# A change to a kernel

A Trainium2 kernel in Tile for eight cores. Each change is traced through the code before it is run; then its result is given, and at the end why.

## The inputs

From the reference program:

~~~python
kernel_name = 'mk_adaln_d1_jaxref_r8_2fb08e'
~~~

The reference program's inputs, by name, type and shape, before any split over the cores:

~~~text
L0_attn_x: bfloat16 [8, 1024, 128]
L0_attn_enc_q: bfloat16 [8, 128, 16]
L0_attn_enc_v: bfloat16 [8, 128, 16]
L0_attn_metric_w1: bfloat16 [128, 64]
L0_attn_metric_b1: bfloat16 [64]
L0_attn_metric_w2: bfloat16 [64, 128]
L0_attn_metric_b2: bfloat16 [128]
L0_attn_base_metric: bfloat16 [8, 16]
L0_attn_hebb_U: bfloat16 [8, 16, 4]
L0_attn_hebb_V: bfloat16 [8, 4, 16]
L0_attn_decoder: bfloat16 [128, 128]
L0_ffn_Wr: bfloat16 [8, 128]
L0_ffn_A: bfloat16 [8, 64, 128]
L0_ffn_Bw: bfloat16 [8, 128, 64]
L0_c: bfloat16 [8, 128]
L0_wmod: bfloat16 [128, 768]
~~~

## The kernel

This version passes the check below. Parts that the changes do not touch are left out, as marked.

~~~python
from contextlib import ExitStack
import numpy as np
import concourse.bass as bass
from concourse import mybir
D = mybir.dt
A = mybir.AluOpType
F = mybir.ActivationFunctionType
X = mybir.AxisListType.X
NH, HD, T, DM = 8, 16, 1024, 128
BIG = 60000.0
SC = 0.25
CHUNKS = ((0, 1, 2), (3,))
def input_shard_spec():
    s = ("core_a", "core_b", "hbm")
    return {"L0_attn_x": (s, None, None), "L0_c": (s, None)}
def _tables():
    p = np.arange(128)
    cols, parts = {}, []
    off = 0
    def add(name, arr):
        nonlocal off
        arr = np.asarray(arr, dtype=np.float64)
        cols[name] = (off, arr.shape[1])
        parts.append(arr)
        off += arr.shape[1]
# ... lines 26 to 28 left out
    cur = np.where(c > i, BIG, 0.0)
    add("mask", np.tile(np.concatenate([prev, np.zeros((128, 32)), cur], 1), (1, 4)))
# ... lines 31 to 36 left out
    kk = np.arange(32)
# ... lines 38 to 40 left out
    sm = np.zeros((128, 8), np.float32)
# ... lines 42 to 46 left out
def _layers():
    for p in (1, 2, 4, 8, 16):
        k = p
        while k >= 1:
            yield p, k
            k //= 2
def kernel(tc, ins, outs):
    nc = tc.nc
    V, S, G, P = nc.vector, nc.scalar, nc.gpsimd, nc.tensor
    f16, f32, bf = D.float16, D.float32, D.bfloat16
    out = outs[0]
    big, cols, sm = _tables()
    NB = big.shape[1]
# ... lines 60 to 63 left out
    LNEXP = "natural_log_exp_and_others"
    with ExitStack() as es:
        sb = es.enter_context(tc.sbuf_pool(name="sb", bufs=1))
        pp = ExitStack()
        ps = pp.enter_context(tc.tile_pool(name="ps", bufs=8, space=bass.MemoryType.PSUM, reuse_waits="tile"))
        def bank(dt=f32, name="bk"):
            return ps.tile([128, 512 if dt == f32 else 1024], dt, name=name, tag="bk")
        def tl(shape, dt, name, **kw):
            return sb.tile(shape, dt, name=name, **kw)
# ... lines 73 to 80 left out
        cs = tl([128, 8], f32, "cs")
# ... lines 82 to 84 left out
        wmod = tl([128, 768], bf, "wmod")
# ... lines 86 to 114 left out
        def cst(name):
            o, n = cols[name]
            return cb[:, o:o + n]
        ident = ident_t[:]
        FT = tl([128, 8, 2, 4, 32], f16, "FT")
        LT = tl([128, 8, 2, 4, 32], f16, "LT")
        wvec = tl([128, 1], f16, "wvec")
        G.tensor_copy(wvec[:], cs[:, 3:4])
        ones1 = tl([1, 128], f16, "ones1")
        G.memset(ones1[:], 1.0)
        one32 = tl([1, 1], f32, "one32")
# ... lines 126 to 132 left out
        vp = tl([128, 32, NH, 32], f16, "vp")
# ... lines 134 to 137 left out
        scol = tl([128, 1], f16, "scol")
# ... lines 139 to 142 left out
        mcol = tl([128, 6], f32, "mcol")
# ... lines 144 to 153 left out
        x8 = xb[:].rearrange("p u k d -> p (u k) d")
# ... lines 155 to 181 left out
        qc = tl([128, T], f16, "qc")
# ... lines 183 to 237 left out
        ft = tl([128, 2, 64 + T], f16, "ft")
# ... lines 239 to 241 left out
        for j in range(2):
# ... lines 243 to 249 left out
            E_ = G if j == 0 else V
# ... lines 251 to 270 left out
        R = [16 * len(c) for c in CHUNKS]
        K = [tl([128, 96, R[c]], f16, f"K{c}") for c in range(2)]
        EE = [tl([128, 96, R[c]], f16, f"EE{c}") for c in range(2)]
        nbuf = [[tl([128, 64, R[c]], f16, f"n{c}{i}") for i in range(2)] for c in range(2)]
        tmp = [tl([128, 16, R[c]], f16, f"tmp{c}") for c in range(2)]
        def layer(c, li, rs, src, dst):
            p, k = LAY[li]
            s_, d_ = src[:, 0:64, rs], dst[:, 0:64, rs]
            if k == p:
                sv = s_.rearrange("p (b two k) r -> p b two k r", two=2, k=k)
                dv = d_.rearrange("p (b two k) r -> p b two k r", two=2, k=k)
                prs = [(sv[:, :, 0], sv[:, :, 1], dv[:, :, 0], dv[:, :, 1])]
            else:
                sv = s_.rearrange("p (b q) r -> p b q r", q=2 * p)
                dv = d_.rearrange("p (b q) r -> p b q r", q=2 * p)
                s2 = sv[:, :, k:2 * p - k, :].rearrange("p b (m two k) r -> p b m two k r", two=2, k=k)
                d2 = dv[:, :, k:2 * p - k, :].rearrange("p b (m two k) r -> p b m two k r", two=2, k=k)
                prs = [(s2[:, :, :, 0], s2[:, :, :, 1], d2[:, :, :, 0], d2[:, :, :, 1])]
            def fl(ap):
                if len(ap.shape) == 5:
                    return ap.rearrange("p b m k r -> p b m (k r)") if rs == slice(0, R[c]) else ap
                return ap.rearrange("p b k r -> p b (k r)") if rs == slice(0, R[c]) else ap
            if p == 2 * k:
                tv = tmp[c][:, 0:16, :].rearrange("p (b k) r -> p b (k r)", k=k)
                a_ = s2[:, :, 0, 0].rearrange("p b k r -> p b (k r)")
                b_ = s2[:, :, 0, 1].rearrange("p b k r -> p b (k r)")
                V.tensor_tensor(tv, a_, b_, A.min)
                V.tensor_tensor(b_, a_, b_, A.max)
                V.tensor_copy(a_, tv)
                return
            for a_, b_, x_, y_ in prs:
                V.tensor_tensor(fl(x_), fl(a_), fl(b_), A.min)
                V.tensor_tensor(fl(y_), fl(a_), fl(b_), A.max)
            if k != p:
                q = 2 * p
                n = 64 // q
                se = src[:, 0:64, :].rearrange("p (b two x) r -> p b two (x r)", two=2, x=p)
                de = dst[:, 0:64, :].rearrange("p (b two x) r -> p b two (x r)", two=2, x=p)
                Rr = R[c]
                V.tensor_copy(de[:, :, 0, 0:k * Rr], se[:, :, 0, 0:k * Rr])
                V.tensor_copy(de[:, :, 1, (p - k) * Rr:], se[:, :, 1, (p - k) * Rr:])
        LAY = list(_layers())
        def scores(c, ul):
            u = CHUNKS[c][ul]
            bks = [sbk[u, hq] if (u, hq) in sbk else bank(name="sp_") for hq in range(4)]
            for hq in range(4):
                if (u, hq) in sbk:
                    continue
                P.matmul(bks[hq][:, 0:384], lhsT=ident, rhs=cst("mask"), start=True, stop=False, skip_group_check=True)
            for t in range(2):
                for bpl in range(2):
                    for s in range(4):
                        for hq in range(4):
                            pr = slice(32 * hq, 32 * hq + 32)
                            g = 8 * u + 4 * bpl + s
                            o = 96 * (2 * t + bpl)
                            P.matmul(bks[hq][32 * s:32 * s + 32, o:o + 96], lhsT=lt[pr, t, 32 * g:32 * g + 32], rhs=ft[pr, t, 32 * g:32 * g + 96], start=False, stop=True, skip_group_check=True)
            rs = slice(16 * ul, 16 * ul + 16)
            kv = K[c][:, :, rs].rearrange("p c (t q b) -> p q t b c", t=2, q=4)
            for hq in range(4):
                src = bks[hq][:, 0:384].rearrange("p (t b c) -> p t b c", t=2, b=2)
                if hq < 3 or c == 1:
                    last = S.activation(kv[:, hq], src, F.Relu)
                else:
                    V.tensor_scalar(kv[:, hq], src, 0.0, None, A.max)
            V.tensor_tensor(K[c][:, 0:32, rs], K[c][:, 0:32, rs], K[c][:, 64:96, rs], A.min)
            if c == 0:
                layer(c, 0, rs, K[c], nbuf[c][0])
            return last
        def expo(c, ul):
            rs = slice(16 * ul, 16 * ul + 16)
            d = tl([128, 64, 16], f32, "dd", tag="dd", bufs=2)
            S.activation(d[:], K[c][:, 0:64, rs], F.Ln, bias=cs[:, 0:1], scale=1.0 / (SC * SC))
            S.activation(d[:], d[:], F.Exp, scale=0.5)
            S.activation(EE[c][:, 0:64, rs], d[:], F.Exp, scale=-1.0)
            G.tensor_tensor(EE[c][:, 64:96, rs], EE[c][:, 0:32, rs], cst("mc").unsqueeze(2).to_broadcast([128, 32, 16]), A.mult)
            G.tensor_tensor(EE[c][:, 0:32, rs], EE[c][:, 0:32, rs], EE[c][:, 64:96, rs], A.subtract)
        def network(c):
            Rr = R[c]
            cur = K[c]
            bi = 0
            for li, (p, k) in enumerate(LAY):
                if p == 2 * k:
                    layer(c, li, slice(0, Rr), cur, cur)
                    continue
                dst = nbuf[c][bi]
                bi ^= 1
                if not (li == 0 and c == 0):
                    layer(c, li, slice(0, Rr), cur, dst)
                cur = dst
            f0 = nbuf[c][bi]
            V.tensor_tensor(f0[:, 0:32, :], cur[:, 0:32, :], cur[:, 32:64, :][:, ::-1, :], A.min)
            V.tensor_tensor(f0[:, 32:48, :], f0[:, 0:16, :], f0[:, 16:32, :], A.max)
            V.tensor_tensor(f0[:, 48:56, :], f0[:, 32:40, :], f0[:, 40:48, :], A.max)
            thr = tl([128, Rr], f16, f"thr{c}")
            V.tensor_reduce(thr[:], f0[:, 48:56, :].rearrange("p c r -> p r c"), X, A.max)
            M = cur
            V.tensor_tensor(M[:], K[c][:, 0:64, :], thr[:].unsqueeze(1).to_broadcast([128, 64, Rr]), A.is_le)
            if c == 0:
                cge = tl([128, 8], f32, "cge")
                V.tensor_reduce(cge[:], M[:, :, 0:16:2].rearrange("p c r -> p r c"), X, A.add)
                eq = tl([128, 8], f32, "eq")
                V.tensor_tensor(eq[:], K[c][:, 32, 0:16:2], thr[:, 0:16:2], A.is_equal)
                V.scalar_tensor_tensor(eq[:], cge[:], -32.0, eq[:], A.add, A.mult)
                V.tensor_tensor(M[:, 32, 0:16:2], M[:, 32, 0:16:2], eq[:], A.subtract)
            W = tl([128, 96, Rr], f16, f"W{c}")
            ws = 16 if c == 0 else 8
            for ul in range(Rr // ws):
                rs = slice(ws * ul, ws * ul + ws)
                V.tensor_tensor(W[:, 0:64, rs], M[:, :, rs], EE[c][:, 0:64, rs], A.mult)
                V.tensor_tensor(W[:, 64:96, rs], M[:, 0:32, rs], EE[c][:, 64:96, rs], A.mult)
            return W
# ... lines 383 to 389 left out
        for g in range(0, 32, 8):
            G.memset(vp[:, g:g + 8].rearrange("p b h e -> p (b h e)").bitcast(f32), 0.0)
        mrow = bank(name="mrow")
        sbc = scol[:, 0:1].to_broadcast([128, 128])
        P.matmul(mrow[:, 0:128], lhsT=sbc, rhs=wmod[:, 256:384], start=True, stop=True)
        P.matmul(mrow[:, 128:256], lhsT=sbc, rhs=wmod[:, 640:768], start=True, stop=True)
        grow = tl([128, 256], f32, "grow")
        gab = tl([128, 256], f32, "gab")
        S.activation(gab[:], mrow[:, 0:256], F.Abs)
        S.activation(grow[:], mrow[:, 0:256], F.Copy)
        G.tensor_scalar(gab[:], gab[:], 0.25, None, A.max)
        G.tensor_scalar(grow[:], grow[:], 0.0, 2.0, A.is_ge, A.mult)
        G.tensor_scalar(grow[:], grow[:], -1.0, None, A.add)
        G.tensor_tensor(grow[:], grow[:], gab[:], A.mult)
        ga_r, gb_r = grow[:, 0:128], grow[:, 128:256]
        decg = tl([128, 128], f16, "decg")
# ... lines 406 to 409 left out
        decp = tl([128, 128], f16, "decp")
        S.activation(decp[:], decg[:], F.Identity, bias=dsum[:])
        xc = tl([128, 8, 128], f16, "xc")
        for k in range(8):
            G.tensor_scalar(xc[:, k, :], x8[:, k, :], mv[:, k, 0:1], None, A.subtract)
        for ul in range(3):
# ... lines 416 to 421 left out
        for gq in range(8):
# ... lines 423 to 426 left out
            vv = vp[0:96, 4 * gq:4 * gq + 4].rearrange("p b (a two) e -> p b a two e", two=2)
            pvv = pv[0:96, :].rearrange("p (b a two e) -> p b a two e", b=4, two=2, e=16)
            for h2 in range(2):
                S.activation(vv[:, :, :, h2, 16 * h2:16 * h2 + 16], pvv[:, :, :, h2, :], F.Relu)
        expo(1, 0)
        gt = tl([128, T], f16, "gt")
# ... lines 433 to 443 left out
        G.tensor_tensor(hm[:], hm0[:].unsqueeze(1).to_broadcast([128, 8, 16]), cst("hblk").rearrange("p (h e) -> p h e", h=8), A.mult)
        for j in range(2):
            sl = slice(512 * j, 512 * j + 512)
            qs = tl([128, 512], bf, "qs", bufs=2)
            G.tensor_tensor(qs[:], qc[:, sl], qc[:, sl], A.mult)
            nq = bank(name="nq")
            P.matmul(nq[:], lhsT=cst("hblk"), rhs=qs[:], start=True, stop=True)
            hh = bank(name="hh")
            P.matmul(hh[:], lhsT=hm[:].rearrange("p h e -> p (h e)"), rhs=qc[:, sl], start=True, stop=True)
            ln = tl([128, 512], f32, "ln", bufs=2)
            S.activation(ln[:], nq[:], F.Ln, bias=cs[:, 2:3])
            gg = tl([128, 512], f32, "gg", bufs=2)
            G.tensor_scalar(gg[:], ln[:], float(np.log(0.04)), 0.1, A.is_gt, A.mult)
            S.activation(ln[:], ln[:], F.Exp, scale=-0.5)
            hs = tl([128, 512], f32, "hs", bufs=2)
            S.activation(hs[:], hh[:], F.Copy)
            G.tensor_tensor(gg[:], ln[:], gg[:], A.mult)
            G.tensor_tensor(gt[:, sl], gg[:], hs[:], A.mult)
        at = tl([128, 4, 128], f16, "at")
        bt = tl([128, 4, 128], f16, "bt")
# ... lines 464 to 468 left out
        G.tensor_tensor(bt[:], bt[:], gb_r.unsqueeze(1).to_broadcast([128, 4, 128]), A.mult)
# ... lines 470 to 473 left out
        cps = tl([128, 130], f16, "cps")
        G.tensor_scalar(cps[:, 0:128], cst("cent"), cb1, None, A.mult)
        G.tensor_copy(cps[:, 128:129], mcol[:, 3:4])
        ap_ = tl([128, 4, 130], f16, "ap_")
# ... lines 478 to 481 left out
        idg = tl([128, 128], f16, "idg")
        G.tensor_tensor(idg[:], ident, gb_r, A.mult)
# ... lines 484 to 513 left out
        l1 = tl([1, 8], f32, "l1")
        S.activation(l1[:], lg[0:1, 0:8], F.Copy, scale=rs0[:])
        G.tensor_tensor(l1[:], l1[:], sbwr[:], A.add)
        m8 = tl([1, 8], f32, "m8")
        V.max(m8[:], l1[:])
        msk = tl([1, 8], f32, "msk")
        G.tensor_scalar(msk[:], l1[:], m8[:, 1:2], None, A.is_ge)
        ls = tl([1, 8], f32, "ls")
        G.tensor_scalar(ls[:], l1[:], m8[:, 0:1], None, A.subtract)
        S.activation(ls[:], ls[:], F.Exp)
        ex = tl([1, 8], f32, "ex")
        G.tensor_tensor(ex[:], ls[:], msk[:], A.mult)
        sm1 = tl([1, 1], f32, "sm1")
        ej = tl([1, 8], f32, "ej")
        S.activation(ej[:], ex[:], F.Copy, accum_out=sm1[:])
        S.activation(sm1[:], sm1[:], F.Ln)
        S.activation(sm1[:], sm1[:], F.Exp, scale=-1.0)
        gv = tl([1, 8, 64], f32, "gv")
        S.activation(gv[:], ex[:].unsqueeze(2).to_broadcast([1, 8, 64]), F.Copy, scale=sm1[:])
        gp = bank(name="gp")
        g2 = gv[:].rearrange("o (j e) r -> o j (e r)", j=4)
        for j in range(4):
            P.matmul(gp[:, j:j + 1], lhsT=g2[:, j, :], rhs=one32[:], start=True, stop=True)
        gc = tl([128, 4], f32, "gc")
        S.activation(gc[:], gp[:, 0:4], F.Copy)
        btg = tl([128, 4, 128], f16, "btg")
        for j in range(4):
            S.activation(btg[:, j, :], bt[:, j, :], F.Copy, scale=gc[:, j:j + 1])
        m2p = bank(name="m2p")
        for j in range(4):
            P.matmul(m2p[:, 0:128], lhsT=ap_[:, j, 0:128], rhs=btg[:, j, :], start=(j == 0), stop=False)
        P.matmul(m2p[:, 0:128], lhsT=cps[:, 0:128], rhs=idg[:], start=False, stop=True)
        k2p = bank(name="k2p")
        for j in range(4):
            P.matmul(k2p[0:1, 0:128], lhsT=ap_[:, j, 128:129], rhs=btg[:, j, :], start=(j == 0), stop=False)
        P.matmul(k2p[0:1, 0:128], lhsT=cps[:, 128:129], rhs=idg[:], start=False, stop=True)
        m2c = tl([128, 128], f16, "m2c")
        k2 = tl([1, 128], f16, "k2")
        S.activation(m2c[:], m2p[:, 0:128], F.Copy)
        S.activation(k2[:], k2p[0:1, 0:128], F.Copy)
        P.matmul(k2p[:, 128:256], lhsT=ones1[:], rhs=k2[:], start=True, stop=True)
        k2b = tl([128, 128], f16, "k2b")
        S.activation(k2b[:], k2p[:, 128:256], F.Copy)
        xk = tl([128, 8, 128], f16, "xk")
        for j in range(2):
            G.tensor_tensor(xk[:, 4 * j:4 * j + 4, :], x8[:, 4 * j:4 * j + 4, :], k2b[:].unsqueeze(1).to_broadcast([128, 4, 128]), A.add)
        late.close()
        pp.close()
        ps2 = es.enter_context(tc.tile_pool(name="ps2", bufs=1, space=bass.MemoryType.PSUM, reuse_waits="tile"))
        def bank2(tag, dt=f32, bufs=1, name=None):
            return ps2.tile([128, 512 if dt == f32 else 1024], dt, name=name or tag, tag=tag, bufs=bufs)
        oT = tl([128, T], f16, "oT")
        ob = tl([128, 4, 2, 128], bf, "ob")
        def finish(c, ul, W):
            u = CHUNKS[c][ul]
            tsl = slice(256 * u, 256 * u + 256)
            fast = c == 1
            wt = tl([96, 16, 128], f16, "wt", bufs=2)
            for g in range(2):
                tp = bank2("wtp", f16, bufs=2)
                for r in range(8):
                    P.transpose(tp[0:96, 128 * r:128 * r + 128], W[:, :, 16 * ul + 8 * g + r], ident)
                src = tp[0:96, :].rearrange("p (r t) -> p r t", r=8)
                if fast and g == 0:
                    V.tensor_copy(wt[:, 8 * g:8 * g + 8, :], src)
                else:
                    S.activation(wt[:, 8 * g:8 * g + 8, :], src, F.Copy)
            dc = bank2("dc")
            dn, cx = dc[:, 0:256], dc[:, 256:512]
            for h in range(NH):
                hp, h2 = h // 2, h % 2
                P.matmul(dn[32 * hp:32 * hp + 32, 0:256], lhsT=cst("onesd")[0:96, 32 * h2:32 * h2 + 32], rhs=wt[:, 2 * h:2 * h + 2, :].rearrange("p r t -> p (r t)"), start=(h2 == 0), stop=(h2 == 1))
# ... lines 586 to 596 left out
            t1 = tl([128, 256], f16, "t1", bufs=2)
            V.tensor_tensor(t1[:], cx, rc[:], A.mult)
            E_ = V if fast else G
            E_.tensor_tensor(t1[:], t1[:], gt[:, tsl], A.add)
            E_.tensor_tensor(oT[:, tsl], t1[:], qc[:, tsl], A.mult)
            xtp = bank2("xtp")
            P.matmul(xtp[:, 0:256], lhsT=decp[:], rhs=oT[:, tsl], start=True, stop=False, skip_group_check=True)
            for k in range(2):
                P.matmul(xtp[:, k:256:2], lhsT=xc[:, 2 * u + k, :], rhs=ident, start=False, stop=True, skip_group_check=True)
            x1T = tl([128, 256], f16, "x1T", bufs=2)
            x1s = tl([128, 256], bf, "x1s", bufs=2)
            S.activation(x1s[:], xtp[:, 0:256], F.Square)
            if fast:
                V.tensor_copy(x1T[:], xtp[:, 0:256])
            else:
                S.activation(x1T[:], xtp[:, 0:256], F.Copy)
# ... lines 613 to 616 left out
            S.activation(rs[:], yp[:, 256:258], F.Ln, bias=cs[:, 1:2], scale=1.0 / 128)
            S.activation(rs[:], rs[:], F.Exp, scale=-0.5)
            x1p = bank2("x1p")
            for k in range(2):
                o = slice(128 * k, 128 * k + 128)
                P.matmul(x1p[:, o], lhsT=oT[:, 256 * u + k:256 * u + 256:2], rhs=decg[:], start=True, stop=False)
                P.matmul(x1p[:, o], lhsT=ident, rhs=xk[:, 2 * u + k, :], start=False, stop=True)
            for k in range(2):
                P.matmul(yp[:, 128 * k:128 * k + 128], lhsT=x1T[:, k:256:2], rhs=m2c[:], start=True, stop=True)
            ys = tl([128, 2, 128], f32, "ys", bufs=2)
            if fast:
                S.activation(ys[:], x1p[:, 0:256].rearrange("p (k d) -> p k d", k=2), F.Copy)
                for k in range(2):
                    V.scalar_tensor_tensor(ob[:, u, k, :], yp[:, 128 * k:128 * k + 128], rs[:, k:k + 1], ys[:, k, :], A.mult, A.add)
                return
            for k in range(2):
                S.activation(ys[:, k, :], yp[:, 128 * k:128 * k + 128], F.Copy, scale=rs[:, k:k + 1])
            V.tensor_tensor(ob[:, u].rearrange("p k d -> p (k d)"), ys[:].rearrange("p k d -> p (k d)"), x1p[:, 0:256], A.add)
        W0 = network(0)
        for ul in range(3):
            finish(0, ul, W0)
        W1 = network(1)
        finish(1, 0, W1)
        evA = tl([128, 8, 768], bf, "evA")
        evB = tl([128, 8, 256], bf, "evB")
        with tc.collective(replica_groups=[list(range(8))], shared_outs=[evA[:], evB[:]], sems=2) as cc:
            ra, rb = cc.sems
            cc.remote_dma_broadcast_einops(evA[:], ob[:, 0:3].rearrange("p u k d -> p (u k d)"), remote_sem=ra, repeat="R p f -> S p R f")
            cc.wait_inc(ra, 16, acquire=[evA[:]])
            cc.remote_dma_broadcast_einops(evB[:], ob[:, 3].rearrange("p k d -> p (k d)"), remote_sem=rb, repeat="R p f -> S p R f")
            cc.wait_inc(rb, 16, acquire=[evB[:]])
        for r in range(8):
            nc.sync.dma_start(out=out[r, 0:768, :].rearrange("(u p k) d -> p u (k d)", p=128, k=2), in_=evA[:, r, :].rearrange("p (u f) -> p u f", u=3))
        oB = out[:, 768:1024, :].rearrange("r (p k) d -> p r (k d)", k=2)
        nc.sync.dma_start(out=oB[:, 0:4], in_=evB[:, 0:4, :])
        nc.scalar.dma_start(out=oB[:, 4:8], in_=evB[:, 4:8, :])
~~~

## The check

Each version is built for the chip and then run in the instruction-level simulator with its race detector on. The run must end, and the outputs must be finite and agree with the reference within bounds. A version can fail by a data race, a semaphore race, a deadlock, NaN or inf, wrong values, a read of memory that it has not written, or a refusal by the build. The simulator fills memory that was never written with NaN and refuses most reads of bytes that still belong to an earlier tile. Tile gives a tile its slot at its first write; tiles of one tag take their slots in the order in which the code first writes them, while other ready work may be reordered; a deadlock over slots is found when the kernel is built.

## Change 1, to the kernel above

~~~diff
--- before.py
+++ after.py
@@ -34,11 +34,15 @@
     od[:, 48:64] = 1.0
     add("onesd", od)
     add("hblk", (p[:, None] // 16 == p[None, :] // 16).astype(float))
+    e8 = np.zeros((128, 128))
+    e8[0:8] = np.arange(8)[:, None] == p[None, :] // 16
+    add("e8", e8)
     kk = np.arange(32)
     add("m32", (p[:, None] // 16 == kk[None, :] // 4).astype(float))
     add("cent", np.eye(128) - 1.0 / 128)
     big = np.concatenate(parts, 1).astype(np.float16)
-    sm = np.zeros((128, 8), np.float32)
+    sm = np.zeros((128, 16), np.float32)
+    sm[:, 8:16] = p[:, None] // 16 == np.arange(8)[None, :]
     sm[:, 0] = 1e-8
     sm[:, 1] = 1e-5
     sm[:, 2] = 1e-18
@@ -78,7 +82,7 @@
         S.preload_act_table_set(LNEXP)
         ccol = tl([128, 1], bf, "ccol")
         nc.sync.dma_start(out=ccol[:], in_=c_d[:, :].rearrange("a d -> d a"))
-        cs = tl([128, 8], f32, "cs")
+        cs = tl([128, 16], f32, "cs")
         nc.sync.dma_start(out=cs[:], in_=sm_d[:, :])
         ident_t = tl([128, 128], f16, "ident")
         nc.sync.dma_start(out=ident_t[:], in_=id_d[:, :])
@@ -235,6 +239,8 @@
             S.activation(ua[:], ua[:], F.Ln, scale=SC * SC)
             srow = tl([128, 128], f16, "srow")
             srow_ins = S.activation(srow[:], ua[:], F.Exp, scale=0.5)
+        for g in range(0, 32, 8):
+            G.memset(vp[:, g:g + 8].rearrange("p b h e -> p (b h e)").bitcast(f32), 0.0)
         ft = tl([128, 2, 64 + T], f16, "ft")
         lt = tl([128, 2, T], f16, "lt")
         sq = tl([128, 8, 8, 16], f32, "sq")
@@ -273,7 +279,18 @@
         EE = [tl([128, 96, R[c]], f16, f"EE{c}") for c in range(2)]
         nbuf = [[tl([128, 64, R[c]], f16, f"n{c}{i}") for i in range(2)] for c in range(2)]
         tmp = [tl([128, 16, R[c]], f16, f"tmp{c}") for c in range(2)]
-        def layer(c, li, rs, src, dst):
+        def layer(c, li, rs, src, dst, defer=False):
+            ops = []
+            def tt(o, a, b, op):
+                ops.append(lambda: V.tensor_tensor(o, a, b, op))
+            def cp(o, a):
+                ops.append(lambda: V.tensor_copy(o, a))
+            emit_layer(c, li, rs, src, dst, tt, cp)
+            if not defer:
+                for f in ops:
+                    f()
+            return ops
+        def emit_layer(c, li, rs, src, dst, tt, cp):
             p, k = LAY[li]
             s_, d_ = src[:, 0:64, rs], dst[:, 0:64, rs]
             if k == p:
@@ -294,22 +311,24 @@
                 tv = tmp[c][:, 0:16, :].rearrange("p (b k) r -> p b (k r)", k=k)
                 a_ = s2[:, :, 0, 0].rearrange("p b k r -> p b (k r)")
                 b_ = s2[:, :, 0, 1].rearrange("p b k r -> p b (k r)")
-                V.tensor_tensor(tv, a_, b_, A.min)
-                V.tensor_tensor(b_, a_, b_, A.max)
-                V.tensor_copy(a_, tv)
+                tt(tv, a_, b_, A.min)
+                tt(b_, a_, b_, A.max)
+                cp(a_, tv)
                 return
             for a_, b_, x_, y_ in prs:
-                V.tensor_tensor(fl(x_), fl(a_), fl(b_), A.min)
-                V.tensor_tensor(fl(y_), fl(a_), fl(b_), A.max)
+                tt(fl(x_), fl(a_), fl(b_), A.min)
+                tt(fl(y_), fl(a_), fl(b_), A.max)
             if k != p:
                 q = 2 * p
                 n = 64 // q
                 se = src[:, 0:64, :].rearrange("p (b two x) r -> p b two (x r)", two=2, x=p)
                 de = dst[:, 0:64, :].rearrange("p (b two x) r -> p b two (x r)", two=2, x=p)
                 Rr = R[c]
-                V.tensor_copy(de[:, :, 0, 0:k * Rr], se[:, :, 0, 0:k * Rr])
-                V.tensor_copy(de[:, :, 1, (p - k) * Rr:], se[:, :, 1, (p - k) * Rr:])
+                cp(de[:, :, 0, 0:k * Rr], se[:, :, 0, 0:k * Rr])
+                cp(de[:, :, 1, (p - k) * Rr:], se[:, :, 1, (p - k) * Rr:])
         LAY = list(_layers())
+        def kmin(c, rs):
+            V.tensor_tensor(K[c][:, 0:32, rs], K[c][:, 0:32, rs], K[c][:, 64:96, rs], A.min)
         def scores(c, ul):
             u = CHUNKS[c][ul]
             bks = [sbk[u, hq] if (u, hq) in sbk else bank(name="sp_") for hq in range(4)]
@@ -333,8 +352,8 @@
                     last = S.activation(kv[:, hq], src, F.Relu)
                 else:
                     V.tensor_scalar(kv[:, hq], src, 0.0, None, A.max)
-            V.tensor_tensor(K[c][:, 0:32, rs], K[c][:, 0:32, rs], K[c][:, 64:96, rs], A.min)
             if c == 0:
+                kmin(c, rs)
                 layer(c, 0, rs, K[c], nbuf[c][0])
             return last
         def expo(c, ul):
@@ -345,41 +364,6 @@
             S.activation(EE[c][:, 0:64, rs], d[:], F.Exp, scale=-1.0)
             G.tensor_tensor(EE[c][:, 64:96, rs], EE[c][:, 0:32, rs], cst("mc").unsqueeze(2).to_broadcast([128, 32, 16]), A.mult)
             G.tensor_tensor(EE[c][:, 0:32, rs], EE[c][:, 0:32, rs], EE[c][:, 64:96, rs], A.subtract)
-        def network(c):
-            Rr = R[c]
-            cur = K[c]
-            bi = 0
-            for li, (p, k) in enumerate(LAY):
-                if p == 2 * k:
-                    layer(c, li, slice(0, Rr), cur, cur)
-                    continue
-                dst = nbuf[c][bi]
-                bi ^= 1
-                if not (li == 0 and c == 0):
-                    layer(c, li, slice(0, Rr), cur, dst)
-                cur = dst
-            f0 = nbuf[c][bi]
-            V.tensor_tensor(f0[:, 0:32, :], cur[:, 0:32, :], cur[:, 32:64, :][:, ::-1, :], A.min)
-            V.tensor_tensor(f0[:, 32:48, :], f0[:, 0:16, :], f0[:, 16:32, :], A.max)
-            V.tensor_tensor(f0[:, 48:56, :], f0[:, 32:40, :], f0[:, 40:48, :], A.max)
-            thr = tl([128, Rr], f16, f"thr{c}")
-            V.tensor_reduce(thr[:], f0[:, 48:56, :].rearrange("p c r -> p r c"), X, A.max)
-            M = cur
-            V.tensor_tensor(M[:], K[c][:, 0:64, :], thr[:].unsqueeze(1).to_broadcast([128, 64, Rr]), A.is_le)
-            if c == 0:
-                cge = tl([128, 8], f32, "cge")
-                V.tensor_reduce(cge[:], M[:, :, 0:16:2].rearrange("p c r -> p r c"), X, A.add)
-                eq = tl([128, 8], f32, "eq")
-                V.tensor_tensor(eq[:], K[c][:, 32, 0:16:2], thr[:, 0:16:2], A.is_equal)
-                V.scalar_tensor_tensor(eq[:], cge[:], -32.0, eq[:], A.add, A.mult)
-                V.tensor_tensor(M[:, 32, 0:16:2], M[:, 32, 0:16:2], eq[:], A.subtract)
-            W = tl([128, 96, Rr], f16, f"W{c}")
-            ws = 16 if c == 0 else 8
-            for ul in range(Rr // ws):
-                rs = slice(ws * ul, ws * ul + ws)
-                V.tensor_tensor(W[:, 0:64, rs], M[:, :, rs], EE[c][:, 0:64, rs], A.mult)
-                V.tensor_tensor(W[:, 64:96, rs], M[:, 0:32, rs], EE[c][:, 64:96, rs], A.mult)
-            return W
         with tc.issue_after(srow_ins.ins):
             for ul in range(3):
                 last = scores(0, ul)
@@ -387,20 +371,20 @@
             late = es.enter_context(ExitStack())
             late.enter_context(tc.issue_after(last.ins))
         late.enter_context(tc.issue_after(gpad.ins))
-        for g in range(0, 32, 8):
-            G.memset(vp[:, g:g + 8].rearrange("p b h e -> p (b h e)").bitcast(f32), 0.0)
+        g2 = mcol[:, 2:6:3]
+        gsg = tl([128, 2], f32, "gsg")
+        gab = tl([128, 2], f32, "gab")
+        gcol = tl([128, 2], f16, "gcol")
+        S.activation(gab[:], g2, F.Abs)
+        G.tensor_scalar(gab[:], gab[:], 0.25, None, A.max)
+        G.tensor_scalar(gsg[:], g2, 0.0, 2.0, A.is_ge, A.mult)
+        G.tensor_scalar(gsg[:], gsg[:], -1.0, None, A.add)
+        G.tensor_tensor(gcol[:], gsg[:], gab[:], A.mult)
         mrow = bank(name="mrow")
-        sbc = scol[:, 0:1].to_broadcast([128, 128])
-        P.matmul(mrow[:, 0:128], lhsT=sbc, rhs=wmod[:, 256:384], start=True, stop=True)
-        P.matmul(mrow[:, 128:256], lhsT=sbc, rhs=wmod[:, 640:768], start=True, stop=True)
+        for j in range(2):
+            P.matmul(mrow[:, 128 * j:128 * j + 128], lhsT=gcol[:, j:j + 1].to_broadcast([128, 128]), rhs=ident, start=True, stop=True)
         grow = tl([128, 256], f32, "grow")
-        gab = tl([128, 256], f32, "gab")
-        S.activation(gab[:], mrow[:, 0:256], F.Abs)
         S.activation(grow[:], mrow[:, 0:256], F.Copy)
-        G.tensor_scalar(gab[:], gab[:], 0.25, None, A.max)
-        G.tensor_scalar(grow[:], grow[:], 0.0, 2.0, A.is_ge, A.mult)
-        G.tensor_scalar(grow[:], grow[:], -1.0, None, A.add)
-        G.tensor_tensor(grow[:], grow[:], gab[:], A.mult)
         ga_r, gb_r = grow[:, 0:128], grow[:, 128:256]
         decg = tl([128, 128], f16, "decg")
         G.tensor_tensor(decg[:], dec[:], ga_r, A.mult)
@@ -424,11 +408,8 @@
             for b in range(4):
                 g = 4 * gq + b
                 P.matmul(pv[0:96, 128 * b:128 * b + 128], lhsT=hT[:, 32 * g:32 * g + 96], rhs=wvf, start=True, stop=True)
-            vv = vp[0:96, 4 * gq:4 * gq + 4].rearrange("p b (a two) e -> p b a two e", two=2)
-            pvv = pv[0:96, :].rearrange("p (b a two e) -> p b a two e", b=4, two=2, e=16)
-            for h2 in range(2):
-                S.activation(vv[:, :, :, h2, 16 * h2:16 * h2 + 16], pvv[:, :, :, h2, :], F.Relu)
-        expo(1, 0)
+            vv = vp[0:96, 4 * gq:4 * gq + 4].rearrange("p b (a two) (x e) -> p (b a) (two x) e", two=2, x=2)[:, :, 0:4:3, :]
+            S.activation(vv, pv[0:96, :].rearrange("p (ba two e) -> p ba two e", two=2, e=16), F.Relu)
         gt = tl([128, T], f16, "gt")
         ub = tl([128, 8, 4], f16, "ub")
         G.tensor_tensor(ub[:], hu[:].unsqueeze(1).to_broadcast([128, 8, 4]), cst("m32").rearrange("p (h k) -> p h k", h=8), A.mult)
@@ -442,23 +423,36 @@
         S.activation(hm0[:], hp_[:, 0:16], F.Copy)
         hm = tl([128, 8, 16], f16, "hm")
         G.tensor_tensor(hm[:], hm0[:].unsqueeze(1).to_broadcast([128, 8, 16]), cst("hblk").rearrange("p (h e) -> p h e", h=8), A.mult)
+        qs = tl([128, T], f32, "qs")
+        nqt = bank(name="nqt")
+        for j in range(2):
+            S.activation(qs[:, 512 * j:512 * j + 512], qc[:, 512 * j:512 * j + 512], F.Square)
+        for b in range(8):
+            P.matmul(nqt[:, 8 * b:8 * b + 8], lhsT=qs[:, 128 * b:128 * b + 128], rhs=cs[:, 8:16], start=True, stop=True)
+        nqs = tl([128, 64], f32, "nqs")
+        S.activation(nqs[:], nqt[:, 0:64], F.Copy)
+        rqe = tl([128, 64], f32, "rqe")
+        S.activation(rqe[:], nqt[:, 0:64], F.Ln, bias=cs[:, 2:3])
+        S.activation(rqe[:], rqe[:], F.Exp, scale=-0.5)
+        G.tensor_scalar(nqs[:], nqs[:], 0.04, 0.1, A.is_gt, A.mult)
+        rqt = tl([128, 64], f16, "rqt")
+        G.tensor_tensor(rqt[:], rqe[:], nqs[:], A.mult)
+        rqp = bank(f16, name="rqp")
+        for b in range(8):
+            P.transpose(rqp[0:8, 128 * b:128 * b + 128], rqt[:, 8 * b:8 * b + 8], ident)
+        rqT = tl([8, T], f16, "rqT")
+        S.activation(rqT[:], rqp[0:8, :], F.Copy)
         for j in range(2):
             sl = slice(512 * j, 512 * j + 512)
-            qs = tl([128, 512], bf, "qs", bufs=2)
-            G.tensor_tensor(qs[:], qc[:, sl], qc[:, sl], A.mult)
-            nq = bank(name="nq")
-            P.matmul(nq[:], lhsT=cst("hblk"), rhs=qs[:], start=True, stop=True)
             hh = bank(name="hh")
             P.matmul(hh[:], lhsT=hm[:].rearrange("p h e -> p (h e)"), rhs=qc[:, sl], start=True, stop=True)
-            ln = tl([128, 512], f32, "ln", bufs=2)
-            S.activation(ln[:], nq[:], F.Ln, bias=cs[:, 2:3])
-            gg = tl([128, 512], f32, "gg", bufs=2)
-            G.tensor_scalar(gg[:], ln[:], float(np.log(0.04)), 0.1, A.is_gt, A.mult)
-            S.activation(ln[:], ln[:], F.Exp, scale=-0.5)
-            hs = tl([128, 512], f32, "hs", bufs=2)
+            hs = tl([128, 512], f16, "hs", bufs=2)
             S.activation(hs[:], hh[:], F.Copy)
-            G.tensor_tensor(gg[:], ln[:], gg[:], A.mult)
-            G.tensor_tensor(gt[:, sl], gg[:], hs[:], A.mult)
+            rb = bank(name="rb")
+            P.matmul(rb[:], lhsT=cst("e8")[0:8, :], rhs=rqT[:, sl], start=True, stop=True)
+            rs_ = tl([128, 512], f16, "rs_", bufs=2)
+            S.activation(rs_[:], rb[:], F.Copy)
+            G.tensor_tensor(gt[:, sl], rs_[:], hs[:], A.mult)
         at = tl([128, 4, 128], f16, "at")
         bt = tl([128, 4, 128], f16, "bt")
         pb = bank(name="pb")
@@ -466,7 +460,6 @@
         for j in range(4):
             P.matmul(pb[:, 128 * j:128 * j + 128], lhsT=fbv[:, j, :], rhs=ident, start=True, stop=True)
         S.activation(bt[:], pb[:].rearrange("p (j d) -> p j d", j=4), F.Copy)
-        G.tensor_tensor(bt[:], bt[:], gb_r.unsqueeze(1).to_broadcast([128, 4, 128]), A.mult)
         pa = bank(name="pa")
         for j in range(4):
             P.matmul(pa[:, 128 * j:128 * j + 128], lhsT=fa[:, j, :], rhs=ident, start=True, stop=True)
@@ -479,8 +472,6 @@
             pj = bank(name="pj")
             P.matmul(pj[:, 0:129], lhsT=at[:, j, :], rhs=cps[:, 0:129], start=True, stop=True)
             S.activation(ap_[:, j, 0:129], pj[:, 0:129], F.Copy)
-        idg = tl([128, 128], f16, "idg")
-        G.tensor_tensor(idg[:], ident, gb_r, A.mult)
         wrt_p = bank(name="wrt_p")
         P.matmul(wrt_p[:, 0:8], lhsT=wr[:], rhs=ident[0:8, 0:8], start=True, stop=True)
         wrt = tl([128, 8], f16, "wrt")
@@ -514,75 +505,121 @@
         l1 = tl([1, 8], f32, "l1")
         S.activation(l1[:], lg[0:1, 0:8], F.Copy, scale=rs0[:])
         G.tensor_tensor(l1[:], l1[:], sbwr[:], A.add)
-        m8 = tl([1, 8], f32, "m8")
-        V.max(m8[:], l1[:])
-        msk = tl([1, 8], f32, "msk")
-        G.tensor_scalar(msk[:], l1[:], m8[:, 1:2], None, A.is_ge)
-        ls = tl([1, 8], f32, "ls")
-        G.tensor_scalar(ls[:], l1[:], m8[:, 0:1], None, A.subtract)
-        S.activation(ls[:], ls[:], F.Exp)
-        ex = tl([1, 8], f32, "ex")
-        G.tensor_tensor(ex[:], ls[:], msk[:], A.mult)
-        sm1 = tl([1, 1], f32, "sm1")
-        ej = tl([1, 8], f32, "ej")
-        S.activation(ej[:], ex[:], F.Copy, accum_out=sm1[:])
-        S.activation(sm1[:], sm1[:], F.Ln)
-        S.activation(sm1[:], sm1[:], F.Exp, scale=-1.0)
-        gv = tl([1, 8, 64], f32, "gv")
-        S.activation(gv[:], ex[:].unsqueeze(2).to_broadcast([1, 8, 64]), F.Copy, scale=sm1[:])
-        gp = bank(name="gp")
-        g2 = gv[:].rearrange("o (j e) r -> o j (e r)", j=4)
-        for j in range(4):
-            P.matmul(gp[:, j:j + 1], lhsT=g2[:, j, :], rhs=one32[:], start=True, stop=True)
-        gc = tl([128, 4], f32, "gc")
-        S.activation(gc[:], gp[:, 0:4], F.Copy)
-        btg = tl([128, 4, 128], f16, "btg")
-        for j in range(4):
-            S.activation(btg[:, j, :], bt[:, j, :], F.Copy, scale=gc[:, j:j + 1])
-        m2p = bank(name="m2p")
-        for j in range(4):
-            P.matmul(m2p[:, 0:128], lhsT=ap_[:, j, 0:128], rhs=btg[:, j, :], start=(j == 0), stop=False)
-        P.matmul(m2p[:, 0:128], lhsT=cps[:, 0:128], rhs=idg[:], start=False, stop=True)
-        k2p = bank(name="k2p")
-        for j in range(4):
-            P.matmul(k2p[0:1, 0:128], lhsT=ap_[:, j, 128:129], rhs=btg[:, j, :], start=(j == 0), stop=False)
-        P.matmul(k2p[0:1, 0:128], lhsT=cps[:, 128:129], rhs=idg[:], start=False, stop=True)
+        def gates():
+            m8 = tl([1, 8], f32, "m8")
+            V.max(m8[:], l1[:])
+            msk = tl([1, 8], f32, "msk")
+            G.tensor_scalar(msk[:], l1[:], m8[:, 1:2], None, A.is_ge)
+            ls = tl([1, 8], f32, "ls")
+            G.tensor_scalar(ls[:], l1[:], m8[:, 0:1], None, A.subtract)
+            S.activation(ls[:], ls[:], F.Exp)
+            ex = tl([1, 8], f32, "ex")
+            G.tensor_tensor(ex[:], ls[:], msk[:], A.mult)
+            sm1 = tl([1, 1], f32, "sm1")
+            ej = tl([1, 8], f32, "ej")
+            S.activation(ej[:], ex[:], F.Copy, accum_out=sm1[:])
+            S.activation(sm1[:], sm1[:], F.Ln)
+            S.activation(sm1[:], sm1[:], F.Exp, scale=-1.0)
+            gv = tl([1, 8, 64], f32, "gv")
+            S.activation(gv[:], ex[:].unsqueeze(2).to_broadcast([1, 8, 64]), F.Copy, scale=sm1[:])
+            gp = bank(name="gp")
+            g2 = gv[:].rearrange("o (j e) r -> o j (e r)", j=4)
+            for j in range(4):
+                P.matmul(gp[:, j:j + 1], lhsT=g2[:, j, :], rhs=one32[:], start=True, stop=True)
+            gc = tl([128, 4], f32, "gc")
+            S.activation(gc[:], gp[:, 0:4], F.Copy)
+            btg = tl([128, 4, 128], f16, "btg")
+            for j in range(4):
+                S.activation(btg[:, j, :], bt[:, j, :], F.Copy, scale=gc[:, j:j + 1])
+            m2p = bank(name="m2p")
+            for j in range(4):
+                P.matmul(m2p[:, 0:128], lhsT=ap_[:, j, 0:128], rhs=btg[:, j, :], start=(j == 0), stop=False)
+            P.matmul(m2p[:, 0:128], lhsT=cps[:, 0:128], rhs=ident, start=False, stop=True)
+            k2p = bank(name="k2p")
+            for j in range(4):
+                P.matmul(k2p[0:1, 0:128], lhsT=ap_[:, j, 128:129], rhs=btg[:, j, :], start=(j == 0), stop=False)
+            P.matmul(k2p[0:1, 0:128], lhsT=cps[:, 128:129], rhs=ident, start=False, stop=True)
+            k2 = tl([1, 128], f16, "k2")
+            m2f = tl([128, 128], f32, "m2f")
+            S.activation(m2f[:], m2p[:, 0:128], F.Copy)
+            G.tensor_tensor(m2c[:], m2f[:], gb_r, A.mult)
+            S.activation(k2[:], k2p[0:1, 0:128], F.Copy)
+            P.matmul(k2p[:, 128:256], lhsT=ones1[:], rhs=k2[:], start=True, stop=True)
+            k2b = tl([128, 128], f32, "k2b")
+            S.activation(k2b[:], k2p[:, 128:256], F.Copy)
+            G.tensor_tensor(k2b[:], k2b[:], gb_r, A.mult)
+            for j in range(2):
+                G.tensor_tensor(xk[:, 4 * j:4 * j + 4, :], x8[:, 4 * j:4 * j + 4, :], k2b[:].unsqueeze(1).to_broadcast([128, 4, 128]), A.add)
         m2c = tl([128, 128], f16, "m2c")
-        k2 = tl([1, 128], f16, "k2")
-        S.activation(m2c[:], m2p[:, 0:128], F.Copy)
-        S.activation(k2[:], k2p[0:1, 0:128], F.Copy)
-        P.matmul(k2p[:, 128:256], lhsT=ones1[:], rhs=k2[:], start=True, stop=True)
-        k2b = tl([128, 128], f16, "k2b")
-        S.activation(k2b[:], k2p[:, 128:256], F.Copy)
         xk = tl([128, 8, 128], f16, "xk")
-        for j in range(2):
-            G.tensor_tensor(xk[:, 4 * j:4 * j + 4, :], x8[:, 4 * j:4 * j + 4, :], k2b[:].unsqueeze(1).to_broadcast([128, 4, 128]), A.add)
-        late.close()
-        pp.close()
-        ps2 = es.enter_context(tc.tile_pool(name="ps2", bufs=1, space=bass.MemoryType.PSUM, reuse_waits="tile"))
-        def bank2(tag, dt=f32, bufs=1, name=None):
-            return ps2.tile([128, 512 if dt == f32 else 1024], dt, name=name or tag, tag=tag, bufs=bufs)
         oT = tl([128, T], f16, "oT")
         ob = tl([128, 4, 2, 128], bf, "ob")
-        def finish(c, ul, W):
-            u = CHUNKS[c][ul]
-            tsl = slice(256 * u, 256 * u + 256)
-            fast = c == 1
-            wt = tl([96, 16, 128], f16, "wt", bufs=2)
-            for g in range(2):
-                tp = bank2("wtp", f16, bufs=2)
-                for r in range(8):
-                    P.transpose(tp[0:96, 128 * r:128 * r + 128], W[:, :, 16 * ul + 8 * g + r], ident)
-                src = tp[0:96, :].rearrange("p (r t) -> p r t", r=8)
-                if fast and g == 0:
-                    V.tensor_copy(wt[:, 8 * g:8 * g + 8, :], src)
-                else:
-                    S.activation(wt[:, 8 * g:8 * g + 8, :], src, F.Copy)
+        W = [tl([128, 96, R[c]], f16, f"W{c}") for c in range(2)]
+        thr = [tl([128, R[c]], f16, f"thr{c}") for c in range(2)]
+        def net(c):
+            Rr = R[c]
+            ops = []
+            cur, bi = K[c], 0
+            for li, (p, k) in enumerate(LAY):
+                if p == 2 * k:
+                    ops += layer(c, li, slice(0, Rr), cur, cur, True)
+                    continue
+                dst = nbuf[c][bi]
+                bi ^= 1
+                if not (li == 0 and c == 0):
+                    ops += layer(c, li, slice(0, Rr), cur, dst, True)
+                cur = dst
+            f0 = nbuf[c][bi]
+            ops.append(lambda: V.tensor_tensor(f0[:, 0:32, :], cur[:, 0:32, :], cur[:, 32:64, :][:, ::-1, :], A.min))
+            ops.append(lambda: V.tensor_tensor(f0[:, 32:48, :], f0[:, 0:16, :], f0[:, 16:32, :], A.max))
+            ops.append(lambda: V.tensor_tensor(f0[:, 48:56, :], f0[:, 32:40, :], f0[:, 40:48, :], A.max))
+            ops.append(lambda: V.tensor_reduce(thr[c][:], f0[:, 48:56, :].rearrange("p c r -> p r c"), X, A.max))
+            ops.append(lambda: V.tensor_tensor(cur[:], K[c][:, 0:64, :], thr[c][:].unsqueeze(1).to_broadcast([128, 64, Rr]), A.is_le))
+            return ops, cur
+        def wmul(E_, c, M, rs):
+            E_.tensor_tensor(W[c][:, 0:64, rs], M[:, :, rs], EE[c][:, 0:64, rs], A.mult)
+            E_.tensor_tensor(W[c][:, 64:96, rs], M[:, 0:32, rs], EE[c][:, 64:96, rs], A.mult)
+        def ties(M):
+            ct = tl([128, 32, 8], f16, "ct")
+            mr = M[:, :, 0:16:2]
+            G.tensor_tensor(ct[:], mr[:, 0:32], mr[:, 32:64], A.add)
+            n = 16
+            while n:
+                G.tensor_tensor(ct[:, 0:n], ct[:, 0:n], ct[:, n:2 * n], A.add)
+                n //= 2
+            eq = tl([128, 8], f16, "eq")
+            G.tensor_tensor(eq[:], K[0][:, 32, 0:16:2], thr[0][:, 0:16:2], A.is_equal)
+            G.tensor_scalar(ct[:, 0], ct[:, 0], -32.0, None, A.add)
+            G.tensor_tensor(eq[:], eq[:], ct[:, 0], A.mult)
+            G.tensor_tensor(eq[:], eq[:], EE[0][:, 32, 0:16:2], A.mult)
+            G.tensor_tensor(W[0][:, 32, 0:16:2], W[0][:, 32, 0:16:2], eq[:], A.subtract)
+        late.close()
+        ET = mybir.EngineType
+        evs = [tl([128, 8, 256], bf, f"ev{u}") for u in range(4)]
+        ps2 = None
+        def bank2(tag, dt=f32, bufs=2, name=None):
+            return ps2.tile([128, 512 if dt == f32 else 1024], dt, name=name or tag, tag=tag, bufs=bufs)
+        st_ = {}
+        def Tr(u, g):
+            c, ul = (0, u) if u < 3 else (1, 0)
+            if g == 0:
+                st_["wt", u] = tl([96, 16, 128], f16, "wt", bufs=2)
+            wt = st_["wt", u]
+            tp = bank2("wtp", f16)
+            for r in range(8):
+                P.transpose(tp[0:96, 128 * r:128 * r + 128], W[c][:, :, 16 * ul + 8 * g + r], ident)
+            src = tp[0:96, :].rearrange("p (r t) -> p r t", r=8)
+            if u == 3 and g == 0:
+                V.tensor_copy(wt[:, 8 * g:8 * g + 8, :], src)
+            else:
+                S.activation(wt[:, 8 * g:8 * g + 8, :], src, F.Copy)
+        def Dn(u):
+            wt = st_["wt", u]
             dc = bank2("dc")
             dn, cx = dc[:, 0:256], dc[:, 256:512]
             for h in range(NH):
                 hp, h2 = h // 2, h % 2
-                P.matmul(dn[32 * hp:32 * hp + 32, 0:256], lhsT=cst("onesd")[0:96, 32 * h2:32 * h2 + 32], rhs=wt[:, 2 * h:2 * h + 2, :].rearrange("p r t -> p (r t)"), start=(h2 == 0), stop=(h2 == 1))
+                P.matmul(dn[32 * hp:32 * hp + 32, :], lhsT=cst("onesd")[0:96, 32 * h2:32 * h2 + 32], rhs=wt[:, 2 * h:2 * h + 2, :].rearrange("p r t -> p (r t)"), start=(h2 == 0), stop=(h2 == 1))
             for bpl in range(2):
                 for s in range(4):
                     g = 8 * u + 4 * bpl + s
@@ -594,59 +631,119 @@
             rc = tl([128, 256], f32, "rc", bufs=2)
             S.activation(rc[:], dn, F.Ln, bias=cs[:, 0:1])
             S.activation(rc[:], rc[:], F.Exp, scale=-1.0)
+            st_["cx", u], st_["rc", u] = cx, rc
+        def Rr_(u):
+            tsl = slice(256 * u, 256 * u + 256)
+            E_ = V if u == 3 else G
             t1 = tl([128, 256], f16, "t1", bufs=2)
-            V.tensor_tensor(t1[:], cx, rc[:], A.mult)
-            E_ = V if fast else G
+            V.tensor_tensor(t1[:], st_["cx", u], st_["rc", u][:], A.mult)
             E_.tensor_tensor(t1[:], t1[:], gt[:, tsl], A.add)
             E_.tensor_tensor(oT[:, tsl], t1[:], qc[:, tsl], A.mult)
-            xtp = bank2("xtp")
-            P.matmul(xtp[:, 0:256], lhsT=decp[:], rhs=oT[:, tsl], start=True, stop=False, skip_group_check=True)
+        def Xs(u):
+            tsl = slice(256 * u, 256 * u + 256)
+            xx = bank2("xx")
+            xtp, x1p = xx[:, 0:256], xx[:, 256:512]
+            P.matmul(xtp, lhsT=decp[:], rhs=oT[:, tsl], start=True, stop=False, skip_group_check=True)
             for k in range(2):
-                P.matmul(xtp[:, k:256:2], lhsT=xc[:, 2 * u + k, :], rhs=ident, start=False, stop=True, skip_group_check=True)
+                P.matmul(xx[:, k:256:2], lhsT=xc[:, 2 * u + k, :], rhs=ident, start=False, stop=True, skip_group_check=True)
+            for k in range(2):
+                o = slice(256 + 128 * k, 256 + 128 * k + 128)
+                P.matmul(xx[:, o], lhsT=oT[:, 256 * u + k:256 * u + 256:2], rhs=decg[:], start=True, stop=False, skip_group_check=True)
+                P.matmul(xx[:, o], lhsT=ident, rhs=xk[:, 2 * u + k, :], start=False, stop=True, skip_group_check=True)
             x1T = tl([128, 256], f16, "x1T", bufs=2)
             x1s = tl([128, 256], bf, "x1s", bufs=2)
-            S.activation(x1s[:], xtp[:, 0:256], F.Square)
-            if fast:
-                V.tensor_copy(x1T[:], xtp[:, 0:256])
+            S.activation(x1s[:], xtp, F.Square)
+            if u == 3:
+                V.tensor_copy(x1T[:], xtp)
             else:
-                S.activation(x1T[:], xtp[:, 0:256], F.Copy)
+                S.activation(x1T[:], xtp, F.Copy)
+            st_["x", u] = (x1T, x1s, x1p)
+        def Vs(u):
+            x1T, x1s, x1p = st_["x", u]
             yp = bank2("yp")
             for k in range(2):
                 P.matmul(yp[:, 256 + k:257 + k], lhsT=x1s[:, k:256:2], rhs=onesb[:], start=True, stop=True)
             rs = tl([128, 2], f32, "rs", bufs=2)
+            for k in range(2):
+                P.matmul(yp[:, 128 * k:128 * k + 128], lhsT=x1T[:, k:256:2], rhs=m2c[:], start=True, stop=True)
             S.activation(rs[:], yp[:, 256:258], F.Ln, bias=cs[:, 1:2], scale=1.0 / 128)
             S.activation(rs[:], rs[:], F.Exp, scale=-0.5)
-            x1p = bank2("x1p")
-            for k in range(2):
-                o = slice(128 * k, 128 * k + 128)
-                P.matmul(x1p[:, o], lhsT=oT[:, 256 * u + k:256 * u + 256:2], rhs=decg[:], start=True, stop=False)
-                P.matmul(x1p[:, o], lhsT=ident, rhs=xk[:, 2 * u + k, :], start=False, stop=True)
-            for k in range(2):
-                P.matmul(yp[:, 128 * k:128 * k + 128], lhsT=x1T[:, k:256:2], rhs=m2c[:], start=True, stop=True)
             ys = tl([128, 2, 128], f32, "ys", bufs=2)
-            if fast:
-                S.activation(ys[:], x1p[:, 0:256].rearrange("p (k d) -> p k d", k=2), F.Copy)
+            if u == 3:
+                S.activation(ys[:], x1p.rearrange("p (k d) -> p k d", k=2), F.Copy)
                 for k in range(2):
                     V.scalar_tensor_tensor(ob[:, u, k, :], yp[:, 128 * k:128 * k + 128], rs[:, k:k + 1], ys[:, k, :], A.mult, A.add)
-                return
-            for k in range(2):
-                S.activation(ys[:, k, :], yp[:, 128 * k:128 * k + 128], F.Copy, scale=rs[:, k:k + 1])
-            V.tensor_tensor(ob[:, u].rearrange("p k d -> p (k d)"), ys[:].rearrange("p k d -> p (k d)"), x1p[:, 0:256], A.add)
-        W0 = network(0)
-        for ul in range(3):
-            finish(0, ul, W0)
-        W1 = network(1)
-        finish(1, 0, W1)
-        evA = tl([128, 8, 768], bf, "evA")
-        evB = tl([128, 8, 256], bf, "evB")
-        with tc.collective(replica_groups=[list(range(8))], shared_outs=[evA[:], evB[:]], sems=2) as cc:
-            ra, rb = cc.sems
-            cc.remote_dma_broadcast_einops(evA[:], ob[:, 0:3].rearrange("p u k d -> p (u k d)"), remote_sem=ra, repeat="R p f -> S p R f")
-            cc.wait_inc(ra, 16, acquire=[evA[:]])
-            cc.remote_dma_broadcast_einops(evB[:], ob[:, 3].rearrange("p k d -> p (k d)"), remote_sem=rb, repeat="R p f -> S p R f")
-            cc.wait_inc(rb, 16, acquire=[evB[:]])
-        for r in range(8):
-            nc.sync.dma_start(out=out[r, 0:768, :].rearrange("(u p k) d -> p u (k d)", p=128, k=2), in_=evA[:, r, :].rearrange("p (u f) -> p u f", u=3))
-        oB = out[:, 768:1024, :].rearrange("r (p k) d -> p r (k d)", k=2)
-        nc.sync.dma_start(out=oB[:, 0:4], in_=evB[:, 0:4, :])
-        nc.scalar.dma_start(out=oB[:, 4:8], in_=evB[:, 4:8, :])
+            else:
+                for k in range(2):
+                    S.activation(ys[:, k, :], yp[:, 128 * k:128 * k + 128], F.Copy, scale=rs[:, k:k + 1])
+                st_["y", u] = (ys, x1p)
+        def Ob(u):
+            ys, x1p = st_["y", u]
+            V.tensor_tensor(ob[:, u].rearrange("p k d -> p (k d)"), ys[:].rearrange("p k d -> p (k d)"), x1p, A.add)
+        def send(u):
+            rs = cc.sems[u]
+            cc.remote_dma_broadcast_einops(evs[u][:], ob[:, u].rearrange("p k d -> p (k d)"), remote_sem=rs, repeat="R p f -> S p R f")
+            cc.wait_inc(rs, 16, acquire=[evs[u][:]])
+            o_ = out[:, 256 * u:256 * u + 256, :].rearrange("r (p k) d -> p r (k d)", k=2)
+            nc.sync.dma_start(out=o_[:, 0:4], in_=evs[u][:, 0:4, :])
+            nc.sync.dma_start(out=o_[:, 4:8], in_=evs[u][:, 4:8, :])
+        opsA, MA = net(0)
+        opsB, MB = net(1)
+        with tc.manual_schedule(engines={ET.DVE}):
+            for i, f in enumerate(opsA):
+                if i == 12:
+                    kmin(1, slice(0, 16))
+                    expo(1, 0)
+                if i == len(opsA) - 3:
+                    gates()
+                f()
+        pp.close()
+        ps2 = es.enter_context(tc.tile_pool(name="ps2", bufs=1, space=bass.MemoryType.PSUM, reuse_waits="tile"))
+        cc = es.enter_context(tc.collective(replica_groups=[list(range(8))], shared_outs=[e_[:] for e_ in evs], sems=4))
+        nb = [0]
+        def dve(n):
+            for f in opsB[nb[0]:nb[0] + n]:
+                f()
+            nb[0] += n
+        with tc.manual_schedule(engines={ET.DVE, ET.PE, ET.Activation, ET.Pool}):
+            wmul(V, 0, MA, slice(16, 32))
+            wmul(V, 0, MA, slice(0, 16))
+            ties(MA)
+            wmul(G, 0, MA, slice(32, 48))
+            Tr(1, 0)
+            Tr(1, 1)
+            Tr(0, 0)
+            Dn(1)
+            Tr(0, 1)
+            dve(19)
+            Rr_(1)
+            Tr(2, 0)
+            Xs(1)
+            Dn(0)
+            Tr(2, 1)
+            dve(17)
+            Rr_(0)
+            Vs(1)
+            dve(5)
+            Ob(1)
+            send(1)
+            Xs(0)
+            Dn(2)
+            dve(100)
+            wmul(V, 1, MB, slice(0, 8))
+            Rr_(2)
+            wmul(V, 1, MB, slice(8, 16))
+            Vs(0)
+            Ob(0)
+            send(0)
+            Tr(3, 0)
+            Xs(2)
+            Tr(3, 1)
+            Dn(3)
+            Vs(2)
+            Ob(2)
+            send(2)
+            Rr_(3)
+            Xs(3)
+            Vs(3)
+            send(3)
~~~

### Trace

1. Hunks in order.
 - `_tables`: adds `e8` (128 f16 columns); `sm` grows to 16 columns, 8:16 being a head indicator; `cs` grows to match.
 - The `vp` memsets move up, before `ft`.
 - `layer` becomes a deferrable op list.
 - `kmin` is split out of `scores`; `network` is removed.
 - The gate row is built from `mcol[:, 2:6:3]`.
 - The `vp` evacuation is one activation.
 - The query norm goes through `nqt`, `rqp`, `rb`.
 - `gb_r` moves from `bt`/`idg` to `m2c`/`k2b`.
 - `gates`, `net`, `wmul`, `ties` are new.
 - `finish` is cut into stages over tags wtp, dc, xx, yp, 2 banks each.
 - Four `evs`, four semaphores and manual schedules replace the old end.

2. Deferred closures. Do the lambdas capture loop variables late? `def tt(o, a, b, op)` binds its operands per call, so each op keeps its own. In `net`, the lambdas capture `f0`, `cur`, `c`, `Rr`, all read after the loop and final there. Counts: 15 layers; five with k==p give 10 ops, four with p==2k give 12, six others give 24, so 46, plus 5 for the tail. `opsB` has 51; `opsA` has 49, since layer 0 ran in `scores`. `dve(19)`, `dve(17)`, `dve(5)` take 41 and `dve(100)` the last 10. No op is lost or repeated.

3. `kmin(1, ...)` at i == 12. Is K[1] minned before use? `opsB` starts in the second manual block, and `expo(1, 0)` follows `kmin` in code. `network` for c=1 also read K[1] only after the min. The call of `scores(1, 0)` is among left-out lines; the old `expo(1, 0)` stood after it, and the new one stands later still. Ordered by tile dependencies.

4. Gate row. `gcol[:, j]` broadcast as lhsT against `ident` gives out[m, n] = gcol[n]: the wanted row. Are columns 2 and 5 right? The old rows used `wmod[:, 256:384]` and `[640:768]`, chunks 2 and 5; `mcol` has six columns and column 3 serves as a shift. Its filling is left out; nothing printed contradicts the match. The sign is 2·(g>=0)-1, times max(|g|, .25), as before. Each half of `mrow` is a single start/stop matmul, so clearing the bits costs no data.

5. `vp` view. `(a two) (x e) -> (b a) (two x) e`: a has stride 64 and count 4, b stride 256, so they merge; two has stride 32, x 16, so they merge. `0:4:3` takes (0,0) and (1,1), which is the old `16 * h2` offset for h2 = 0 and 1. The untouched halves keep the memset zeros, which precede in code.

6. Query norm. `nqt[:, 8b:8b+8]` = qs block transposed times the head indicator, both fp32, K = 128. Could f16 `rqt` overflow? Below 0.04 the factor is 0 and `rqe` is at most about 1e9 in f32, finite; above it `rqe` < 5, times 0.1. The transpose yields [8, 128] blocks filling 1024 f16 columns, one bank. `e8[0:8]` has one at p//16, so `rb` spreads head rows back to 16 channels. Heads and token blocks agree, and all of rows 0:8 are written.

7. `gb_r` moved. It scales the free axis of `bt` and `idg`, hence of the sums; multiplying `m2f` and `k2b` afterwards is equal algebraically. `gp`, `m2p`, `k2p` come from `ps` before `pp.close()`. `m2c` and `xk` are declared before `gates()` runs and written in it before `Xs`/`Vs` read them. The local `g2` in `gates` does not clash with the outer one.

8. `ties`. The fold adds halves 64 to 32, then n = 16, 8, 4, 2, 1, leaving the count in row 0; counts up to 64 are exact in f16. The old form was (M - eq·(cge-32))·EE; the new one subtracts eq·(cge-32)·EE from W row 32. Rows 64:96 read M[0:32], untouched either way. `wmul(V, 0, MA, slice(0, 16))` precedes it and `Tr(0, 0)` follows. GpSimd sees SBUF only, as the Trainium skill's PSUM page demands.

9. PSUM in `ps2`: four tags of two make 8 banks, exactly the memory. Slots along the schedule: dc goes 1, 0, 2, 3, and Dn(2) needs `Rr_(1)`, Dn(3) needs `Rr_(0)`, both earlier. xx goes 1, 0, 2, 3: Xs(2) needs Ob(1), Xs(3) needs Ob(0), both earlier. wt: Tr(2,0) needs Dn(1); Tr(3,0) needs Dn(0). ys: Vs(2) needs Ob(1), Vs(3) needs Ob(0). x1T: Xs(2) needs Vs(1), Xs(3) needs Vs(0). Every awaited release stands earlier, so in-order engines meet no cycle.

10. Shared bank `xx`. Does the x1p start spoil xtp? The PSUM page says a start clears bits, not data, over the bank and written quadrants. The xtp group (one start, two strided adds) is issued completely before. For k=0, start then add; k=1's start follows k=0's add. No open group loses a partial sum. ACT and DVE reads follow in code; the bank is one tile and its cross-engine accesses are ordered by Tile's same-bank tracking.

11. `dn`: hp runs 0..3, each quadrant start then stop, before the cx matmuls; the cx lines are partly left out and unchanged. `yp` holds four single matmuls with no accumulation, all before the Ln read.

12. Sends. Could a wait be met by another send? Each u has its own `cc.sems[u]`, waited once at 16, and its own `evs[u]` with `acquire`. `ob[:, u]` is written before `send(u)` in the order 1, 0, 2, 3 on every core, so no core waits on a peer that is waiting for a later send. Both output DMAs follow the acquire. The four `evs` total 16384 bytes, equal to evA plus evB. A collective held open around compute is new; the Trainium skill does not say anything against it.

13. Space: qs at 4 KiB, rqT at 2 KiB and small tiles against removed ln, gg and fp32 hs buffers; a net reduction.

14. Weighing. The riskiest new access is the xx bank, holding two products; finishing the xtp matmuls before x1p's first start closes it. Residual doubt sits in the long-open collective and the left-out `mcol` lines. No printed line shows a fault, so a pass is forecast.

Verdict before the run: it passes the check (chance of passing: 72 in 100).

### Result

The version was refused by the build.

~~~text
AssertionError: tensor_tensor on nc.gpsimd: is_equal with in0 dt.float16, in1 dt.float16 and out dt.float16 has no Pool-engine datapath: with a floating-point out the Pool engine runs only pow, or add, subtract and mult on floating-point inputs (neuron-cc: NCC_IBIR766 "the Pool engine only supports pow/add/subtract/mult for float TensorTensor", or NCC_IXCG966 / NCC_IXCG083 when in0 is a 32- or 64-bit integer); use nc.vector.tensor_tensor
~~~

## Trying a fix

The message refuses a `tensor_tensor` on `nc.gpsimd` with `is_equal`, both inputs and the output float16: with a floating-point output, Pool runs only pow, add, subtract and mult. The line is in `ties`: `G.tensor_tensor(eq[:], K[0][:, 32, 0:16:2], thr[0][:, 0:16:2], A.is_equal)`. The old `network` made this comparison on `V`; the change rewrote the tie correction for `G` and narrowed `eq` to f16. A repair can compute the 0/1 flag on an engine with that comparison and leave the count on Pool. Moving this one line to `V` does so, as the message proposes. The other printed `G.tensor_tensor` calls use add, subtract or mult. The comparisons in `G.tensor_scalar` are another instruction, which the passing kernel already uses with `is_ge` and `is_gt`.

~~~diff
--- before.py
+++ after.py
@@ -589,5 +589,5 @@
                 n //= 2
             eq = tl([128, 8], f16, "eq")
-            G.tensor_tensor(eq[:], K[0][:, 32, 0:16:2], thr[0][:, 0:16:2], A.is_equal)
+            V.tensor_tensor(eq[:], K[0][:, 32, 0:16:2], thr[0][:, 0:16:2], A.is_equal)
             G.tensor_scalar(ct[:, 0], ct[:, 0], -32.0, None, A.add)
             G.tensor_tensor(eq[:], eq[:], ct[:, 0], A.mult)
~~~

VectorE ran the same comparison before the change. In the manual order it now follows two `wmul(V, ...)` calls, and its inputs `K[0]` and `thr[0]` need nothing from Pool's fold, so no cycle arises; Pool's multiply by `ct` waits for `eq`. No tile or byte is added. The refusal stopped tracing before the sends and before scheduling, so a hidden fault in the long-open collective, the slots or the left-out `mcol` columns is the main risk. Chance of passing: 66 in 100.

The patched version passed the check.

The run confirms that the `V` form clears the refusal and that no second fault hid behind it; the patched version was not run on a chip. The patch cures the fault that the build reported. It gives up a small part of the change: one comparison of the tie correction returns to VectorE's fixed order, ahead of `dve(19)`, while the rest of `ties` stays on Pool.

## Why change 1 failed

The rule comes from the message: what Pool accepts in a two-tensor operation depends on the operator together with the dtypes. `K`, `thr` and `eq` are all `f16` here, so the output is floating-point and the comparison has no path there. Before the change the same operator was safe because `network` issued it on `V`. Narrowing `eq` from f32 to f16 made no difference to the rule, since both outputs are floating-point.

On a chip. The build refuses this version, so no program exists and nothing reaches a chip.

The trace in hindsight. Step 8 stopped short, though what it states holds. It examined `ties` for counts, algebra and order, and closed its engine question with "GpSimd sees SBUF only". That settles the memory of the operands and leaves the operator and dtype unexamined. Step 14's "No printed line shows a fault" falls with it, because the `is_equal` line in `ties` is printed in the diff.

The printed code gave a warning. Every `G.tensor_tensor` printed in the passing kernel uses `A.mult`, `A.add` or `A.subtract`, and the `is_equal` of two tensors stood on `V`. The new line was thus the only pairing without a precedent, although the message's rule itself was not printed.

Step 12 also reasons as if `cc.wait_inc` held a core. By default it only declares a coming count; later accesses to the acquired `evs[u]` wait for it. Its finding on the sends does not suffer, and the patched version passed with them. The op counts of step 2, 51 and 49, hold.

To carry over. When a change moves a two-tensor operation from `nc.vector` to `nc.gpsimd`, check its operator together with the input and output dtypes, not only that its operands lie in SBUF: with a floating-point output, Pool takes only pow, or add, subtract and mult on floating-point inputs, so `is_equal` and every other comparison of two tensors is refused there.
